# A change to a kernel

A Trainium2 kernel in Tile for eight cores. Each change is traced through the code before it is run; then its result is given, and at the end why.

## The inputs

From the reference program:

~~~python
kernel_name = 'mk_seq_preln_d1_jaxref_r4_5cbb7b'
_drawn_inputs = setup_float32
def setup_float32(seed: int=0):
    np.random.seed(seed)
    _w = jnp.asarray
    def _L0_attn_setup():
        import jax, jax.numpy as jnp
        import numpy as np
        B, S, E = (2, 1024, 256)
        H = 16
        W = 64
        def _chunk3(x):
            prev = jnp.pad(x[:, :-1], ((0, 0), (1, 0), (0, 0), (0, 0), (0, 0)))
            nxt = jnp.pad(x[:, 1:], ((0, 0), (0, 1), (0, 0), (0, 0), (0, 0)))
            return jnp.stack([prev, x, nxt], axis=-1)
        key = jax.random.key(0)
        ks = jax.random.split(key, 4)
        hs = jax.random.normal(ks[0], (B, S, E), jnp.float32)
        def lin(k):
            kw, kb = jax.random.split(k)
            return (jax.random.normal(kw, (E, E), jnp.float32) * 0.02, jax.random.normal(kb, (E,), jnp.float32) * 0.02)
        Wq, bq = lin(ks[1])
        Wk, bk = lin(ks[2])
        Wv, bv = lin(ks[3])
        return {'hidden_states': hs, 'Wq': Wq, 'bq': bq, 'Wk': Wk, 'bk': bk, 'Wv': Wv, 'bv': bv}
    _L0_attn_in = _L0_attn_setup()
    def _L0_ffn_setup():
        import jax, jax.numpy as jnp
        import numpy as np
        D = 256
        H = 1024
        E = 8
        TOPK = 2
        CAP_F = 1.25
        key = jax.random.key(0)
        ks = jax.random.split(key, 6)
        sc = 0.02
        return {'x': jax.random.normal(ks[0], (4, 512, D), jnp.float32), 'Wg': jax.random.normal(ks[1], (D, E), jnp.float32) * sc, 'bg': jnp.zeros((E,), jnp.float32), 'W1': jax.random.normal(ks[2], (E, D, H), jnp.float32) * sc, 'W2': jax.random.normal(ks[3], (E, D, H), jnp.float32) * sc, 'W3': jax.random.normal(ks[4], (E, H, D), jnp.float32) * sc}
    _L0_ffn_in = _L0_ffn_setup()
    _d = {'L0_attn_hidden_states': _L0_attn_in['hidden_states'], 'L0_attn_Wq': _L0_attn_in['Wq'], 'L0_attn_bq': _L0_attn_in['bq'], 'L0_attn_Wk': _L0_attn_in['Wk'], 'L0_attn_bk': _L0_attn_in['bk'], 'L0_attn_Wv': _L0_attn_in['Wv'], 'L0_attn_bv': _L0_attn_in['bv'], 'L0_ffn_Wg': _L0_ffn_in['Wg'], 'L0_ffn_bg': _L0_ffn_in['bg'], 'L0_ffn_W1': _L0_ffn_in['W1'], 'L0_ffn_W2': _L0_ffn_in['W2'], 'L0_ffn_W3': _L0_ffn_in['W3']}
    _x0 = _d['L0_attn_hidden_states']
    _d['L0_attn_hidden_states'] = jax.random.normal(jax.random.fold_in(jax.random.key(0), 1), (32, 512, 256), dtype=_x0.dtype)
    del _x0
    return _d
def setup_float32(seed=0):
    import zlib
    import numpy as np
    out = dict(_drawn_inputs(seed))
    spreads = {'L0_ffn_bg': (0.0, 0.749)}
    factors = {'L0_attn_Wq': 8.0,
     'L0_attn_bq': 8.0,
     'L0_attn_Wk': 8.0,
     'L0_attn_bk': 200.0,
     'L0_attn_bv': 2.787,
     'L0_ffn_Wg': 3.457,
     'L0_ffn_W1': 3.033,
     'L0_ffn_W2': 3.0,
     'L0_ffn_W3': 2.999}
    for name, (base, spread) in spreads.items():
        noise = np.random.default_rng([zlib.crc32(name.encode()), seed]).standard_normal(out[name].shape)
        drawn = base * np.exp(spread * noise) if base else spread * noise
        out[name] = jnp.asarray(drawn.astype(out[name].dtype))
    for name, factor in factors.items():
        out[name] = (out[name] * factor).astype(out[name].dtype)
    return out
def setup_inputs():
    return {k: jnp.asarray(v).astype(jnp.bfloat16) for k, v in setup_float32(0).items()}
~~~

## The kernel

This version passes the check below. Parts that the changes do not touch are left out, as marked.

~~~python
from contextlib import ExitStack
from itertools import chain
import concourse.bass as bass
import concourse.tile as tile
from concourse import mybir
from concourse.libnrt import PhysicalAddress, logical_to_physical_core_id
from concourse.masks import make_identity
from concourse.replica_groups import get_dma_mask_from_physical
from concourse.kernels.custom_comms.mesh import (
    tile_mesh_alltoall_device,
)
BF = mybir.dt.bfloat16
F16 = mybir.dt.float16
F32 = mybir.dt.float32
I32 = mybir.dt.int32
U32 = mybir.dt.uint32
ALU = mybir.AluOpType
ACTF = mybir.ActivationFunctionType
AX = mybir.AxisListType
NSTEP = 4
NE = 8
CAP = 2560
EPS = 1e-5
T1 = 2
PHASES = ((0, 1), (1, T1))
NPASS = -(-(18 - 1 - T1) // T1)
HALF = 1024
VS = 4096
RW = 304
BIG = 65536.0
DEN_LO = 1e-20
DEN_HI = 1e30
REDO = 32
GROUPS = [list(range(8))]
def input_shard_spec():
    return {}
def bc(ap, shape):
    return ap.to_broadcast(shape)
class K:
    def __init__(self, tc, ins, outs):
        self.tc = tc
        self.nc = tc.nc
        self.ins = ins
        self.out = outs[0]
    def consts(self, pool, psum):
        nc, ins = self.nc, self.ins
        self.ident = pool.tile([128, 128], F16, name="ident")
        make_identity(nc, self.ident[:])
        self.identb = identb = pool.tile([128, 128], BF, name="identb")
        make_identity(nc, identb[:])
        ones = pool.tile([128, 128], F16, name="ones")
        nc.vector.memset(ones[:], 1.0)
        self.ones = ones
        self.c128 = pool.tile([128, 128], F16, name="c128")
        nc.vector.memset(self.c128[:], 1.0 / 128)
        def mask(name, pattern, base, cm, op):
            m = pool.tile([128, 128], F16, name=name)
            nc.gpsimd.affine_select(m[:], ones[:], pattern, op, 0.0, base=base, channel_multiplier=cm)
            return m
# ... lines 60 to 62 left out
        le16b = pool.tile([128, 128], F16, name="le16b")
# ... lines 64 to 68 left out
        self.m_eq = pool.tile([128, 128], F16, name="m_eq")
        nc.vector.tensor_copy(self.m_eq[:], tri_strict[:])
        self.m_all0 = pool.tile([128, 128], F16, name="m_all0")
        p0 = pool.tile([128, 1], F32, name="p0")
        self.p0 = p0
        pi = pool.tile([128, 1], I32, name="pi")
        nc.gpsimd.iota(pi[:], [[0, 1]], base=0, channel_multiplier=1)
        pb = pool.tile([128, 1], I32, name="pb")
# ... lines 77 to 79 left out
        self.m_pre = pool.tile([128, 128], F16, name="m_pre")
        nc.vector.tensor_scalar(self.m_pre[:], lt16[:], p0[:], None, ALU.mult)
        po = pool.tile([128, 1], I32, name="po")
        nc.vector.tensor_single_scalar(po[:], pi[:], 16, ALU.bitwise_and)
        modd = pool.tile([128, 1], F32, name="modd")
        nc.vector.tensor_single_scalar(modd[:], po[:], 0.0, ALU.not_equal)
        meven = pool.tile([128, 1], F32, name="meven")
        nc.vector.tensor_single_scalar(meven[:], po[:], 0.0, ALU.is_equal)
        self.modd, self.meven = modd, meven
        self.iota8 = pool.tile([128, 8], U32, name="iota8")
        nc.gpsimd.iota(self.iota8[:], [[1, 8]], base=0, channel_multiplier=0)
        nc.vector.tensor_single_scalar(self.base_loc[:], self.iota8[:], float(VS), ALU.mult)
        self.floor1 = pool.tile([128, 8], F32, name="floor1")
        nc.vector.tensor_single_scalar(self.floor1[:], self.base_loc[:], 128.0, ALU.add)
        i128 = pool.tile([128, 128], I32, name="i128")
        nc.gpsimd.iota(i128[:], [[1, 128]], base=0, channel_multiplier=0)
        self.iota128 = pool.tile([128, 128], F16, name="iota128")
        nc.vector.tensor_copy(self.iota128[:], i128[:])
        ih = pool.tile([128, 8, 3], I32, name="ih")
        nc.gpsimd.iota(ih[:], [[VS // 128, 8], [1, 3]], base=0, channel_multiplier=0)
        self.hlist = pool.tile([128, 24], F16, name="hlist")
        self.hlist0 = pool.tile([128, 24], F16, name="hlist0")
        nc.gpsimd.tensor_copy(self.hlist0[:], ih[:].rearrange("p a b -> p (a b)"))
        nc.gpsimd.tensor_copy(self.hlist[:], self.hlist0[:])
        ni = pool.tile([128, 16], I32, name="ni")
        nc.gpsimd.iota(ni[:], [[512, 4], [16, 4]], base=0, channel_multiplier=1)
        p48 = pool.tile([128, 1], I32, name="p48")
        nc.vector.tensor_single_scalar(p48[:], pi[:], 4, ALU.arith_shift_right)
        p48f = pool.tile([128, 1], F32, name="p48f")
        nc.vector.tensor_single_scalar(p48f[:], p48[:], 48.0, ALU.mult)
        self.nidx = pool.tile([128, 16], F32, name="nidx")
        nc.vector.tensor_scalar(self.nidx[:], ni[:], p48f[:], None, ALU.add)
        self.trash = [pool.tile([128, 1], F32, name=f"trash{ph}") for ph in range(2)]
        for ph in range(2):
            nc.vector.tensor_single_scalar(self.trash[ph][:], pi[:], float(HALF * (ph + 1)), ALU.add)
        self.mhalf = pool.tile([128, 4], F32, name="mhalf")
        nc.gpsimd.memset(self.mhalf[:], -0.5)
        cnt = pool.tile([128, 2], I32, name="cnt")
        nc.gpsimd.iota(cnt[:, 0:1], [[0, 1]], base=0, channel_multiplier=1)
        nc.gpsimd.iota(cnt[:, 1:2], [[0, 1]], base=127, channel_multiplier=-1)
        cf = pool.tile([128, 2], F32, name="cf")
        nc.vector.tensor_copy(cf[:], cnt[:])
        ge1 = pool.tile([128, 2], F32, name="ge1")
        nc.vector.tensor_single_scalar(ge1[:], cf[:], 63.5, ALU.is_lt)
        z1 = pool.tile([128, 2], F32, name="z1")
# ... lines 125 to 130 left out
        for i, nm in enumerate(["Wq", "Wk", "Wv"]):
            w = pool.tile([128, 2, 256], BF, name="wld", bufs=2)
            nc.scalar.dma_start(w[:], ins["L0_attn_" + nm][:, :].rearrange("(t p) d -> p t d", p=128))
            ps = psum.tile([128, 2, 256], BF, name="tp", tag="tp")
# ... lines 135 to 139 left out
            o = pool.tile([128, 2, 256], BF, name="wT" + nm)
# ... lines 141 to 146 left out
        bq16 = pool.tile([128, 2], BF, name="bq16")
        nc.scalar.dma_start(
            bq16[:], ins["L0_attn_bq"][:].rearrange("(t p) -> p t", p=128), allow_slow_non_contiguous=True
        )
        self.bq = pool.tile([128, 2], F32, name="bq")
        nc.vector.tensor_single_scalar(self.bq[:], bq16[:], 0.25, ALU.mult)
        bk16 = pool.tile([128, 2], BF, name="bk16")
        nc.scalar.dma_start(
            bk16[:], ins["L0_attn_bk"][:].rearrange("(t p) -> p t", p=128), allow_slow_non_contiguous=True
        )
        bk32 = pool.tile([128, 2], F32, name="bk32")
        nc.vector.tensor_single_scalar(bk32[:], bk16[:], -1.0, ALU.mult)
        hm = pool.tile([128, 8], F32, name="hm")
        nc.gpsimd.memset(hm[:], 1.0)
        hm2 = pool.tile([128, 8], F32, name="hm2")
        nc.gpsimd.affine_select(hm2[:], hm[:], [[-16, 8]], ALU.is_ge, 0.0, base=0, channel_multiplier=1)
        hm3 = pool.tile([128, 8], F32, name="hm3")
        nc.gpsimd.affine_select(hm3[:], hm2[:], [[16, 8]], ALU.is_ge, 0.0, base=15, channel_multiplier=-1)
        self.BKn = pool.tile([128, 2, 8], F16, name="BKn")
        for g in range(2):
            nc.vector.tensor_scalar(self.BKn[:, g, :], hm3[:], bk32[:, g:g + 1], None, ALU.mult)
        self.bv = pool.tile([128, 256], BF, name="bv")
        nc.scalar.dma_start(self.bv[:], ins["L0_attn_bv"][:].unsqueeze(0).to_broadcast([128, 256]))
        self.bg = pool.tile([128, 8], BF, name="bg")
        nc.scalar.dma_start(self.bg[:], ins["L0_ffn_bg"][:].unsqueeze(0).to_broadcast([128, 8]))
        self.Wg = pool.tile([128, 2, 8], BF, name="Wg")
        nc.scalar.dma_start(self.Wg[:], ins["L0_ffn_Wg"][:, :].rearrange("(k p) e -> p k e", p=128))
    def load_weights(self, pool, es):
        nc, ins = self.nc, self.ins
        for e in es:
            w1 = pool.tile([128, 2, 1024], BF, name=f"W1_{e}", bufs=1)
            nc.sync.dma_start(w1[:], ins["L0_ffn_W1"][e].rearrange("(k p) h -> p k h", p=128))
            w2 = pool.tile([128, 2, 1024], BF, name=f"W2_{e}", bufs=1)
            nc.sync.dma_start(w2[:], ins["L0_ffn_W2"][e].rearrange("(k p) h -> p k h", p=128))
            w3 = pool.tile([128, 8, 256], BF, name=f"W3_{e}", bufs=1)
            nc.sync.dma_start(w3[:], ins["L0_ffn_W3"][e].rearrange("(k p) d -> p k d", p=128))
            self.W1.append(w1)
            self.W2.append(w2)
            self.W3.append(w3)
    def rstd(self, pool, mv, tag):
        nc = self.nc
        ve = pool.tile([128, 4], F32, name="ve", tag=tag + "ve")
        nc.vector.tensor_single_scalar(ve[:], mv[:, :, 1], EPS, ALU.add)
        r = pool.tile([128, 4], F32, name="rs", tag=tag + "rs")
        nc.gpsimd.tensor_tensor(r[:], ve[:], self.mhalf[:], ALU.pow)
        nb = pool.tile([128, 4], F32, name="nb", tag=tag + "nb")
        nc.gpsimd.tensor_tensor(nb[:], mv[:, :, 0], r[:], ALU.mult)
        nc.gpsimd.tensor_scalar(nb[:], nb[:], -1.0, None, ALU.mult)
        return ve, r, nb
    def load_x(self, j):
        nc = self.nc
        x = self.ins["L0_attn_hidden_states"]
        xt = self.apool.tile([128, 4, 256], BF, name=f"xt{j}", bufs=1)
        nc.sync.dma_start(
            xt[:], x[bass.ds(self.pid + 8 * j, 1), :, :].rearrange("b (t p) d -> p (b t) d", p=128)
        )
        self.xt.append(xt)
    def norm1(self, j):
        nc, pool = self.nc, self.apool
        xt = self.xt[j]
        st = pool.tile([128, 4, 6], F32, name="st")
        mv = pool.tile([128, 4, 2], F32, name="mv")
        for h in range(2):
            for t in (2 * h, 2 * h + 1):
                nc.vector.bn_stats(st[:, t, :], xt[:, t, :])
            for t in (2 * h, 2 * h + 1):
                nc.vector.bn_aggr(mv[:, t, :], st[:, t, :])
# ... lines 214 to 217 left out
        xh = pool.tile([128, 4, 256], F16, name=f"xh{j % 3}", bufs=1)
        self.xh.append(xh)
        for t in range(4):
            nc.gpsimd.tensor_scalar(
                xh[:, t, :], xt[:, t, :], rs[:, t:t + 1], nb[:, t:t + 1], ALU.mult, ALU.add
            )
        yield
        yield
    def front(self, j, safe=False):
        nc, pool = self.nc, self.apool
        xt, xh = self.xt[j], self.xh[j]
        yield
        xT = pool.tile([128, 2, 576], F16, name="xT", bufs=1)
        tp = self.transposes(xh, self.pp, "pj")
        yield
        nc.vector.tensor_copy(xT[:, :, 0:512], tp[:])
        nc.vector.tensor_copy(xT[:, :, 512:576], xT[:, :, 0:64])
        yield
        QT = pool.tile([128, 2, 512], F16, name="QT")
        Kb = pool.tile([128, 2, 8, 2, 64], F16, name="Kb")
        pad = self.pad[j % 2]
        Vb = self.Vb[j % 2]
        self.fr.append((xt, QT, Kb, Vb, pad))
        for g in range(2):
            pss = []
            for W in (self.WqT, self.WkT):
                ps = self.pp.tile([128, 512], F32, name="pj", tag="pj")
# ... lines 245 to 250 left out
            Kr = pool.tile([128, 512], F16, name="Kr")
# ... lines 252 to 258 left out
        for w2 in range(2):
            pss = []
            for w in (2 * w2, 2 * w2 + 1):
                sh = w // 2
                ps = self.pp.tile([128, 2, 256], F32, name="pj", tag="pj")
                for ci in range(2):
                    c = 4 * (w % 2) + 2 * ci + sh
                    for k in range(2):
# ... lines 267 to 269 left out
                        )
                    nc.tensor.matmul(ps[:, ci, :], self.c128[:], self.bv[:], start=False, stop=True)
                pss.append(ps)
            yield
            for w, ps in zip((2 * w2, 2 * w2 + 1), pss):
                sh = w // 2
                for par in range(2):
                    lo = par * 64
                    c = 4 * (w % 2) + sh + par
                    src = ps[lo:lo + 64, :, :].rearrange("p c (r q d) -> p c r q d", q=2, d=16)[:, :, :, par, :]
                    copy = nc.scalar.copy
                    if c < 6:
                        copy(Vb[lo:lo + 64, c:c + 3:2, :, par * 17:par * 17 + 16], src)
                    else:
                        for ci in range(2):
                            copy(Vb[lo:lo + 64, (c + 2 * ci) % 8, :, par * 17:par * 17 + 16], src[:, ci])
            yield
        ps = self.pp.tile([128, 2, 16], F32, name="pj", tag="pj")
        for mi, m in ((0, 0), (1, 3)):
            for g in range(2):
                nc.tensor.matmul(
                    ps[:, mi, g * 8:(g + 1) * 8], QT[:, g, m * 128:(m + 1) * 128], self.BKn[:, g, :],
                    start=True, stop=True,
                )
        yield
# ... lines 295 to 299 left out
    def scores(self, j, g, k):
        nc = self.nc
        xt, QT, Kb, Vb, pad = self.fr[j]
        P = self.P[g]
        lo = 128 if k == 0 else 64
        hi = 384 if k == 3 else 448
        tiles = [self.psS.tile([128, 2, 512], F32, name=f"S{h}", tag=f"S{h}") for h in range(2)]
        for h in range(2):
            for ci in range(2):
# ... lines 309 to 314 left out
                for r in (2 * h, 2 * h + 1):
                    nc.tensor.matmul(
                        tiles[h][:, r % 2, base:base + (q1 - q0)],
                        Kb[r * 32:(r + 1) * 32, g, c, :, :],
                        QT[r * 32:(r + 1) * 32, g, q0:q1],
                        start=True,
                        stop=True,
                    )
            nc.scalar.activation(P[:, 2 * h:2 * h + 2, k, lo:hi], tiles[h][:, :, lo:hi], ACTF.Exp)
    def pv(self, j, g, m):
        nc, pool = self.nc, self.apool
        xt, QT, Kb, Vb, pad = self.fr[j]
        P = self.P[g]
        if g == 0 and m == 0:
            self.at.append(pool.tile([128, 4, 256], F32, name="at"))
            self.dn.append(pool.tile([128, 64], F32, name="dn"))
        po = self.po.tile([128, 136], F32, name="po", tag="po")
        for r in range(4):
            srcs = [(P[:, r, m, 128:256], 2 * m), (P[:, r, m, 256:384], 2 * m + 1)]
            if m > 0:
                srcs.append((P[:, r, m - 1, 384:512], 2 * m - 1))
            if m < 3:
                srcs.append((P[:, r, m + 1, 0:128], 2 * m + 2))
            for i, (l, c) in enumerate(srcs):
                nc.tensor.matmul(
                    po[:, r * 34:(r + 1) * 34], l, Vb[:, c, g * 4 + r, :], start=(i == 0), stop=(i == len(srcs) - 1)
                )
        self.evac = (j, g, m, po)
    def finish_pv(self):
        if self.evac is None:
            return
        nc, pool = self.nc, self.apool
        j, g, m, po = self.evac
        self.evac = None
        at, dn, pad = self.at[j], self.dn[j], self.fr[j][4]
        pov = po[:].rearrange("p (h d) -> p h d", d=17)
        rec = dn[:, (m * 2 + g) * 8:(m * 2 + g + 1) * 8]
        if m in (0, 3):
            den = pool.tile([128, 8], F32, name="den")
# ... lines 354 to 360 left out
        nc.vector.tensor_tensor(
            at[:, m, g * 128:(g + 1) * 128].rearrange("p (h d) -> p h d", d=16),
            pov[:, :, 0:16],
            rec.unsqueeze(2).to_broadcast([128, 8, 16]),
            ALU.mult,
        )
    def attention(self):
        nc, E = self.nc, mybir.EngineType
        with self.tc.manual_schedule(engines={E.PE, E.Activation, E.DVE, E.Pool}):
            self.evac = None
            for j in range(2):
                for _ in self.norm1(j):
                    pass
                if j == 0:
                    for _ in self.front(0):
                        pass
            self.load_weights(self.wts, range(NE - 1))
            nc.sync.dma_start(self.yy[0][HALF:HALF + 128, :], self.zt[:])
            for i in list(range(8)) + [16]:
                nc.sync.dma_start(self.yy[1][i * 128:(i + 1) * 128, :], self.zt[:])
            norms = chain(self.norm1(2), self.norm1(3))
            fronts, posts, i = [], [], 0
            def run(gens):
                return [p for p in gens if next(p, 0) is None]
            while i < 8 * NSTEP + 4:
                if i % 8 == 2 and i < 8 * NSTEP - 8:
                    fronts.append(self.front(i // 8 + 1))
                if i % 8 == 1 and 8 < i < 8 * NSTEP + 4:
                    posts.append(self.post(i // 8 - 1))
                self.finish_pv()
                posts, fronts = run(posts), run(fronts)
                if i < 8 * NSTEP:
                    j, r = divmod(i, 8)
                    self.scores(j, r // 4, r % 4)
                if 4 <= i < 8 * NSTEP + 4:
                    j, r = divmod(i - 4, 8)
                    self.pv(j, r // 4, r % 4)
# ... lines 398 to 403 left out
    def drain(self):
        while self.posts:
            self.posts = [p for p in self.posts if next(p, 0) is None]
    def transposes(self, src, pool, tag):
        nc = self.nc
        ps = pool.tile([128, 2, 512], F16, name="tp", tag=tag)
        for t in range(4):
            for k in range(2):
                nc.tensor.transpose(
                    ps[:, k, t * 128:(t + 1) * 128], src[:, t, k * 128:(k + 1) * 128], self.ident[:]
                )
        return ps
    def post(self, j):
        nc, pool = self.nc, self.apool
        last = j == NSTEP - 1
        xt, x1, dn = self.xt[j], self.at[j], self.dn[j]
        st = pool.tile([128, 4, 6], F32, name="st2")
        mv = pool.tile([128, 4, 2], F32, name="mv2")
        lag = 1 if last else 2
        for t in range(4 + lag):
# ... lines 424 to 427 left out
            if t < 4:
                nc.gpsimd.tensor_tensor(x1[:, t, :], x1[:, t, :], xt[:, t, :], ALU.add)
            if t < 3 + lag:
                yield
        ve, rs, nb = self.rstd(pool, mv, "b")
        snd = pool.tile([128, 4, RW], F16, name="snd")
# ... lines 434 to 442 left out
        gd = pool.tile([128, 2, 64], F32, name="gd")
        bad = pool.tile([128, 1], F32, name="bad")
        nc.vector.tensor_single_scalar(gd[:, 0, :], dn[:], 1.0 / DEN_HI, ALU.is_ge)
        nc.vector.scalar_tensor_tensor(gd[:, 1, :], dn[:], 1.0 / DEN_LO, gd[:, 0, :], ALU.is_le, ALU.mult)
        nc.vector.tensor_reduce(bad[:], gd[:, 1, :], AX.X, ALU.min)
        nc.vector.tensor_scalar(
# ... lines 449 to 456 left out
        xT = pool.tile([128, 2, 512], F16, name="x2T", bufs=1)
        tp = self.transposes(snd, self.po, "po")
        nc.vector.tensor_mul(mv[:, :, 1], ve[:], rs[:])
        nc.vector.tensor_copy(snd[:, :, 300:302], mv[:])
# ... lines 461 to 468 left out
        pg = self.po.tile([128, 4, 8], F32, name="pg", tag="po")
# ... lines 470 to 475 left out
        lg = pool.tile([128, 4, 8], F32, name="lg")
        nc.vector.tensor_tensor(lg[:], pg[:], self.bg[:].unsqueeze(1).to_broadcast([128, 4, 8]), ALU.add)
        mx = pool.tile([128, 4, 8], F32, name="mx")
        mi = pool.tile([128, 4, 8], U32, name="mi")
# ... lines 480 to 483 left out
        dv = pool.tile([128, 4], F32, name="dv")
# ... lines 485 to 492 left out
        th = pool.tile([128, 4], F32, name="th")
# ... lines 494 to 497 left out
        pc = self.po.tile([128, 5, 9], F32, name="pc", tag="po")
# ... lines 499 to 515 left out
        rcv = self.apool.tile([128, 4, RW], F16, name="rcv")
        tile_mesh_alltoall_device(
            self.tc, rcv[:], snd[:], "R (S p) t f -> S (R p) t f", replica_groups=GROUPS
        )
        if not last:
# ... lines 521 to 524 left out
        S = [128, 4, 8]
        pr = self.po.tile([128, 7, 9], F32, name="pr", tag="po")
        for t in range(4):
            for u in range(4):
                m = self.m_le if u < t else (self.m_eq if u == t else self.m_lt)
                nc.tensor.matmul(pr[:, t, 0:8], m[:], rcv[:, u, 256:264], start=(u == 0), stop=(u == 3))
        nc.tensor.matmul(pr[:, 5, :], self.m_pre[:], rcv[:, 0, 291:300], start=True, stop=True)
        for u in range(4):
            nc.tensor.matmul(pr[:, 4, 0:8], self.ones[:], rcv[:, u, 256:264], start=(u == 0), stop=(u == 3))
        nc.tensor.matmul(pr[:, 6, :], self.m_all0[:], rcv[:, 0, 291:300], start=True, stop=True)
        vals = self.vals[:, j]
        for a in range(2):
# ... lines 537 to 539 left out
        slot = pool.tile(S, F32, name="slot")
        gp = pool.tile([128, 8], F32, name="gp")
        seq = pool.tile(S, F32, name="seq")
# ... lines 543 to 549 left out
        prod = pool.tile([128, 2, 4, 8], F32, name="prod")
# ... lines 551 to 554 left out
        ia = pool.tile([128, 8], F32, name="ia")
        nc.vector.tensor_reduce(ia[:], prod[:].rearrange("p c t e -> p (c t) e"), AX.X, ALU.add)
        ii = pool.tile([128, 8], I32, name="ii")
        nc.vector.tensor_copy(ii[:], ia[:])
        hl = pool.tile([128, 2, 8], I32, name="hl")
# ... lines 560 to 570 left out
        pi = self.po.tile([128, 2, 24], F32, name="pi", tag="po")
# ... lines 572 to 577 left out
        for ph in range(0 if j < 2 else 1, 2):
            for t in range(4):
                nc.sync.dma_start(self.nview(self.xin[ph], j, t), rcv[:, t, 0:256])
        if j == 1:
            self.finish_route(0)
        ms = pool.tile([128, 4, 2], F32, name="ms")
        nc.vector.tensor_add(ms[:], rcv[:, :, 300:302], rcv[:, :, 302:304])
        res = pool.tile([128, 4, 256], BF, name="res", bufs=1)
# ... lines 586 to 589 left out
        for t in range(4):
            nc.sync.dma_start(self.nview(self.yy[j // 2], j, t), res[:, t, :])
    def invert(self, pool, pi, hf, vals):
        nc = self.nc
        eq = pool.tile([128, 8, 24], F16, name="eq")
# ... lines 595 to 598 left out
        oh = pool.tile([128, 8, 2, 24], F16, name="oh", bufs=1)
# ... lines 600 to 603 left out
        for i in range(8):
            ol = pool.tile([128, 128], F16, name="ol", bufs=8)
# ... lines 606 to 609 left out
    def nview(self, d, j, t):
        return d[j * 512:(j + 1) * 512, :].rearrange("(r t p) f -> t r p f", r=8, t=4)[t]
    def finish_route(self, ph):
        nc = self.nc
        i0, nt = PHASES[ph]
        n = NE * nt
        src = self.info[:].rearrange("p a (e i) -> p a e i", e=NE)[:, :, :, i0:i0 + nt]
        f = self.cst.tile([128, 2, NE, nt], F32, name=f"inf{ph}")
        nc.vector.tensor_copy(f[:], src)
        f2 = f[:].rearrange("p a e i -> p a (e i)")
        gidx = self.cst.tile([128, n], I32, name=f"gidx{ph}")
        didx = self.cst.tile([128, n], I32, name=f"didx{ph}")
        d = self.cst.tile([128, n], F32, name=f"d{ph}")
        z = self.cst.tile([128, n], F32, name=f"z{ph}")
        nc.vector.tensor_copy(gidx[:], f2[:, 0])
        nc.vector.tensor_single_scalar(z[:], f2[:, 1], 0.0, ALU.is_equal)
        nc.vector.tensor_scalar(d[:], f2[:, 0], -1.0, self.trash[ph][:], ALU.mult, ALU.add)
        nc.vector.tensor_mul(d[:], d[:], z[:])
        nc.vector.tensor_add(didx[:], d[:], f2[:, 0])
        self.idx[ph] = (gidx, didx, f2)
    def ffn(self, ph, e):
        nc, pool = self.nc, self.fpool
        i0, nt = PHASES[ph]
        N = nt * 128
        gidx, didx, inf = self.idx[ph]
        xr = pool.tile([128, nt, 256], F16, name="xr", tag=f"xr{ph}", bufs=3)
        for i in range(nt):
            nc.gpsimd.indirect_dma_start(
                xr[:, i, :],
                None,
                self.xin[ph][:, :],
                bass.IndirectOffsetOnAxis(ap=gidx[:, e * nt + i:e * nt + i + 1], axis=0),
            )
        ps = self.ptf.tile([128, 2, N], F16, name="ftp", tag="ftp")
        for i in range(nt):
            for k in range(2):
                nc.tensor.transpose(
                    ps[:, k, i * 128:(i + 1) * 128], xr[:, i, k * 128:(k + 1) * 128], self.ident[:]
                )
        XT = pool.tile([128, 2, N], F16, name="XT", tag=f"XT{ph}")
        nc.vector.tensor_copy(XT[:], ps[:])
        h = pool.tile([128, 8, N], BF, name="h", tag=f"h{ph}")
        U = 512 // N
        for u in range(8 // U):
            pa = self.pab.tile([128, U, N], F32, name="pa", tag="pa")
            pb = self.pab.tile([128, U, N], F32, name="pb", tag="pb")
            for p, W in ((pa, self.W1[e]), (pb, self.W2[e])):
                for v in range(U):
                    hh = u * U + v
                    for k in range(2):
                        nc.tensor.matmul(
                            p[:, v, :], W[:, k, hh * 128:(hh + 1) * 128], XT[:, k, :], start=(k == 0), stop=(k == 1)
                        )
            sl = pool.tile([128, U, N], F32, name="sl", tag="sl")
            nc.scalar.activation(sl[:], pa[:], ACTF.Silu)
            nc.vector.tensor_tensor(h[:, u * U:(u + 1) * U, :], sl[:], pb[:], ALU.mult)
        for i in range(nt):
            py = self.pyp.tile([128, 256], F32, name="py", tag="py")
            for hh in range(8):
                nc.tensor.matmul(
                    py[:], h[:, hh, i * 128:(i + 1) * 128], self.W3[e][:, hh, :], start=(hh == 0), stop=(hh == 7)
                )
            c = e * nt + i
            y = pool.tile([128, 256], BF, name="y", tag="y", bufs=4)
            nc.scalar.activation(y[:], py[:], ACTF.Copy, scale=inf[:, 1, c:c + 1])
            nc.gpsimd.indirect_dma_start(
                self.yy[ph][:, :],
                bass.IndirectOffsetOnAxis(ap=didx[:, c:c + 1], axis=0),
                y[:],
                None,
                compute_op=ALU.add,
            )
    def run(self):
        nc, tc = self.nc, self.tc
        self.pid = nc.sync.partition_id()
        with ExitStack() as outer:
            def sb(name, bufs=1, st=outer):
                return st.enter_context(tc.sbuf_pool(name=name, bufs=bufs))
            def pm(name, bufs=1, st=outer):
                return st.enter_context(tc.psum_pool(name=name, bufs=bufs))
            self.cst = cst = sb("cst")
            dram = outer.enter_context(tc.tile_pool(name="dram", bufs=1, space=bass.MemoryType.DRAM))
            self.xin = [dram.tile([HALF * (p + 1), 256], F16, name=f"xin{p}") for p in range(2)]
            self.yy = [dram.tile([HALF * (p + 1) + 128, 256], BF, name=f"yy{p}") for p in range(2)]
            self.hf = cst.tile([128, NSTEP, 2, 8], F32, name="hf")
            self.vals = cst.tile([128, NSTEP, 2, 4, 2], F16, name="vals")
            self.info = cst.tile([128, 2, 24], F32, name="info")
            self.idx = [None, None]
            self.base_loc = cst.tile([128, 8], F32, name="base_loc")
            self.base_glb = cst.tile([128, 9], F32, name="base_glb")
            nc.vector.memset(self.base_glb[:], 0.0)
            with tc.psum_pool(name="pt0", bufs=1) as pt0:
                self.consts(cst, pt0)
            self.zt = cst.tile([128, 256], BF, name="zt")
            nc.gpsimd.memset(self.zt[:], 0.0)
            with ExitStack() as mid:
                self.wts = sb("wts", 1, mid)
                self.W1, self.W2, self.W3 = [], [], []
                self.apool = sb("att", 2, mid)
                self.po = pm("po", 2, mid)
                with ExitStack() as inn:
                    ap1 = sb("att1", 1, inn)
                    self.psS, self.pp = pm("psS", 1, inn), pm("pp", 2, inn)
                    self.P = [ap1.tile([128, 4, 4, 512], BF, name=f"P{g}") for g in range(2)]
                    self.Vb = [ap1.tile([128, 8, 8, 34], F16, name=f"Vb{g}") for g in range(2)]
                    self.pad = [ap1.tile([128, 2, 16], F32, name=f"pad{g}") for g in range(2)]
                    for g in range(2):
                        nc.gpsimd.memset(self.P[g][:, :, :, 0:64], 0.0)
                        nc.gpsimd.memset(self.P[g][:, :, :, 448:512], 0.0)
                        nc.gpsimd.memset(self.Vb[g][:], 0.0)
                        nc.gpsimd.memset(self.Vb[g][0:64, :, :, 16:17], 1.0)
                        nc.gpsimd.memset(self.Vb[g][64:128, :, :, 33:34], 1.0)
                    self.xt, self.xh, self.fr, self.at, self.dn = [], [], [], [], []
                    for j in range(NSTEP):
                        self.load_x(j)
                    self.attention()
                with ExitStack() as inn:
                    self.ffn_pools(sb, pm, inn)
                    self.drain()
                    for e in range(NE):
                        self.ffn(0, e)
                    self.finish_route(1)
                    code = self.overflow()
                    for e in range(NE):
                        self.ffn(1, e)
                n = nc.values_load(code[0:1, 0:1], min_val=0, max_val=NPASS + REDO)
                with tc.If(n > 0):
                    with tc.If(n < REDO):
                        self.extra(n, sb, pm)
                    with tc.If(n >= REDO):
                        self.redo(sb, pm)
            with tc.sbuf_pool(name="fin", bufs=1) as fp:
                fa = fp.tile([128, 8, 4096], BF, name="fa")
                self.gather0(fa)
                ov = self.out.rearrange("b (t r p) d -> r (b t) (p d)", r=8, p=16)
                with tc.If(self.pid == 0):
                    for r in range(8):
                        nc.sync.dma_start(ov[r], fa[:, r, :])
    def ffn_pools(self, sb, pm, st):
        self.fpool = sb("ffn", 2, st)
        self.pab, self.ptf, self.pyp = pm("pab", 2, st), pm("ptf", 1, st), pm("pyp", 1, st)
        for w in (self.W1, self.W2, self.W3):
            del w[NE - 1:]
        self.load_weights(self.fpool, [NE - 1])
    def redo(self, sb, pm):
        nc, tc = self.nc, self.tc
        nc.vector.tensor_single_scalar(self.base_loc[:], self.iota8[:], float(VS), ALU.mult)
        nc.vector.memset(self.base_glb[:], 0.0)
        nc.vector.tensor_copy(self.hlist[:], self.hlist0[:])
        for i in range(8):
            nc.sync.dma_start(self.yy[1][i * 128:(i + 1) * 128, :], self.zt[:])
        self.xh, self.fr, self.at, self.dn = [], [], [], []
        with ExitStack() as inn:
            ap1 = sb("att2", 1, inn)
            self.spool = sb("safe", 2, inn)
            self.pp, self.psr = pm("pp", 2, inn), pm("psr", 2, inn)
            self.Vb = [ap1.tile([128, 8, 8, 34], F16, name=f"Vb{g}") for g in range(2)]
            self.pad = [ap1.tile([128, 2, 16], F32, name=f"pad{g}") for g in range(2)]
            self.Ps = [ap1.tile([128, 4, 128], BF, name=f"Ps{g}") for g in range(2)]
            self.nopad = ap1.tile([128, 2], F32, name="nopad")
            nc.vector.tensor_scalar(self.nopad[:], self.haspad[:], -1.0, 3e38, ALU.add, ALU.mult)
            for g in range(2):
                nc.gpsimd.memset(self.Ps[g][:, 0, 64:128], 0.0)
                nc.gpsimd.memset(self.Ps[g][:, 3, 0:64], 0.0)
                nc.gpsimd.memset(self.Vb[g][:], 0.0)
                nc.gpsimd.memset(self.Vb[g][0:64, :, :, 16:17], 1.0)
                nc.gpsimd.memset(self.Vb[g][64:128, :, :, 33:34], 1.0)
            for j in range(NSTEP):
                for gen in (self.norm1(j), self.front(j, True)):
                    for _ in gen:
                        pass
                self.safe_attention(j)
                for _ in self.post(j):
                    pass
        with ExitStack() as inn:
            self.ffn_pools(sb, pm, inn)
            for e in range(NE):
                self.ffn(0, e)
            self.finish_route(1)
            code = self.overflow()
            for e in range(NE):
                self.ffn(1, e)
        n = nc.values_load(code[0:1, 0:1], min_val=0, max_val=NPASS + REDO)
        self.extra(n & (REDO - 1), sb, pm)
    def extra(self, n, sb, pm):
        with ExitStack() as inn:
            self.ffn_pools(sb, pm, inn)
            with self.tc.For_i(0, n):
                self.extra_pass()
    def safe_attention(self, j):
        nc, pool = self.nc, self.spool
        xt, QT, Kb, Vb, pad = self.fr[j]
        mx = pool.tile([128, 4, 16], F32, name="smx")
        for m in range(4):
            c0, c1 = max(0, 2 * m - 1), min(8, 2 * m + 3)
            for g in range(2):
                for r in range(4):
                    rows, h = slice(r * 32, (r + 1) * 32), g * 8 + 2 * r
                    ps = self.psr.tile([128, c1 - c0, 2, 64], F32, name="sr", tag="sr")
                    nc.tensor.matmul(
                        ps[:].rearrange("p c q i -> p (c q i)"), QT[rows, g, m * 128:(m + 1) * 128],
                        Kb[rows, g, c0:c1, :, :].rearrange("p c q i -> p (c q i)"), start=True, stop=True,
                    )
                    for half in range(2):
                        hs = slice(half * 64, half * 64 + 64)
                        a0 = max(0, 2 * m - 1 + half) - c0
                        a1 = min(8, 2 * m + 2 + half) - c0
                        nc.vector.tensor_reduce(
                            mx[hs, m, h:h + 2], ps[hs, a0:a1].rearrange("p c q i -> p q c i"), AX.XY, ALU.max
                        )
        for i in range(2):
            pm = pool.tile([128, 16], F32, name="spm")
            nc.vector.tensor_scalar(pm[:], pad[:, i], self.nopad[:, i:i + 1], None, ALU.add)
            nc.vector.tensor_max(mx[:, 3 * i], mx[:, 3 * i], pm[:])
        nm = pool.tile([128, 2, 4, 16], BF, name="snm")
        nc.vector.tensor_single_scalar(nm[:, 0], mx[:], -1.0, ALU.mult)
        res = pool.tile([128, 4, 16], F32, name="sres")
# ... lines 827 to 833 left out
        self.at.append(self.apool.tile([128, 4, 256], F32, name="at"))
        self.dn.append(self.apool.tile([128, 64], F32, name="dn"))
        for m in range(4):
            for g in range(2):
                po = self.po.tile([128, 136], F32, name="po", tag="po")
                for r in range(4):
                    rows, h = slice(r * 32, (r + 1) * 32), g * 8 + 2 * r
                    L = pool.tile([128, 2, 2, 64], BF, name="sL")
                    nc.vector.tensor_copy(L[:], nm[:, :, m, h:h + 2].unsqueeze(3).to_broadcast([128, 2, 2, 64]))
                    P = self.Ps[r % 2]
                    ps = self.psr.tile([128, 4, 128], F32, name="sk", tag="sk")
                    cs = [(i, 2 * m - 1 + i) for i in range(4) if 0 <= 2 * m - 1 + i < 8]
                    for i, c in cs:
                        nc.tensor.matmul(
                            ps[:, i, :], Kb[rows, g, c, :, :], QT[rows, g, m * 128:(m + 1) * 128],
                            start=True, stop=False,
                        )
                        for a in range(2):
                            nc.tensor.matmul(
                                ps[:, i, :], L[:, a].rearrange("p q i -> p (q i)"), self.identb[:],
                                start=False, stop=(a == 1),
                            )
                    for i, c in cs:
                        lo, hi = (0, 64, 128)[i == 3:][0], 64 if i == 0 else 128
                        nc.scalar.activation(P[:, i, lo:hi], ps[:, i, lo:hi], ACTF.Exp)
                    for i, c in cs:
                        nc.tensor.matmul(
                            po[:, r * 34:(r + 1) * 34], P[:, i, :], Vb[:, c, g * 4 + r, :],
                            start=(i == cs[0][0]), stop=(i == cs[-1][0]),
                        )
                self.evac = (j, g, m, po)
                self.finish_pv()
    def overflow(self):
        nc, pool = self.nc, self.fpool
        ti = pool.tile([128, 3, NSTEP, 8], I32, name="ti", bufs=1)
        nc.vector.tensor_copy(ti[:, 0], self.hf[:, :, 0, :])
        nc.vector.tensor_single_scalar(ti[:, 1], ti[:, 0], 31, ALU.bitwise_and)
        tf = pool.tile([128, 2, NSTEP * 8], F32, name="tf", bufs=1)
        nc.vector.tensor_copy(tf[:, 0], ti[:, 1].rearrange("p j i -> p (j i)"))
        nc.vector.tensor_scalar(
            tf[:, 1].rearrange("p (j i) -> p j i", j=NSTEP), self.hf[:, :, 0, :], 256.0, -64.0, ALU.is_ge, ALU.mult
        )
        nc.vector.tensor_add(tf[:, 0], tf[:, 0], tf[:, 1])
        hit = pool.tile([128, NPASS], F16, name="hit", bufs=1)
        junk = pool.tile([128, NSTEP * 8], F32, name="junk", bufs=1)
        for p in range(NPASS):
            nc.vector.tensor_single_scalar(junk[:], tf[:, 0], 1 + T1 + T1 * p - 0.5, ALU.is_ge)
            with nc.allow_low_precision("counts up to 32"):
                nc.vector.tensor_reduce(hit[:, p:p + 1], junk[:], AX.X, ALU.max)
        ps = self.pyp.tile([128, NPASS], F32, name="po_hit", tag="py")
        nc.tensor.matmul(ps[:], self.ones[:], hit[:], start=True, stop=True)
        need = pool.tile([128, NPASS + 1], F32, name="need", bufs=1)
        nc.vector.tensor_single_scalar(need[:, 0:NPASS], ps[:], 0.5, ALU.is_ge)
        nc.vector.tensor_reduce(need[:, NPASS:], need[:, 0:NPASS], AX.X, ALU.add)
        bad = pool.tile([128, 1], F32, name="badg", bufs=1)
        nc.vector.tensor_scalar(bad[:], self.base_glb[:, 8:9], 0.5, float(REDO), ALU.is_ge, ALU.mult)
        over = self.cst.tile([128, 1], I32, name="over")
        nc.vector.tensor_add(over[:], need[:, NPASS:], bad[:])
        return over
    def extra_pass(self):
        nc, pool = self.nc, self.fpool
        nc.vector.tensor_single_scalar(self.hlist[:], self.hlist[:], float(T1), ALU.add)
        pi = self.pyp.tile([128, 2, 24], F32, name="pi2", tag="py")
        for j in range(NSTEP):
            self.invert(pool, pi, self.hf[:, j], self.vals[:, j])
            if j == 0:
                nc.vector.tensor_copy(self.info[:], pi[:])
            else:
                nc.vector.tensor_tensor(self.info[:], pi[:], self.info[:], ALU.add)
        self.finish_route(1)
        for e in range(NE):
            self.ffn(1, e)
    def gather0(self, fa):
        tc = self.tc
        lo = [y[0:HALF, :].rearrange("(p i) f -> p (i f)", p=64) for y in self.yy]
        hi = self.yy[1][HALF:2 * HALF, :].rearrange("(p i) f -> p (i f)", p=64)
        with tc.collective(replica_groups=GROUPS, shared_outs=[fa[:]], sems=1) as cc:
            for arm in tc.SwitchCoreId([mybir.EngineType.Pool], n=256):
                me = arm.logical % 8
                phys = [logical_to_physical_core_id(arm.logical - me + r, arm.node_id_4) for r in range(8)]
                masks = [get_dma_mask_from_physical(p, phys[0]) for p in phys]
                to = PhysicalAddress.from_phys(phys[0])
                cc.remote_dma_fused([
                    bass.RemoteDMATransfer(
                        dma_engine_mask=masks[me], srcs=lo, alu_op=1,
                        dsts=[bass.Dst(fa[0:64, me, :], rid=to.rid, pnc=to.pnc, write_sem=cc.sems[0].sem)],
                    )
                ])
                cc.remote_dma_fused([
                    bass.RemoteDMATransfer(
                        dma_engine_mask=masks[me], srcs=[hi], alu_op=0,
                        dsts=[bass.Dst(fa[64:128, me, :], rid=to.rid, pnc=to.pnc, write_sem=cc.sems[0].sem)],
                    )
                ])
                if me == 0:
                    cc.wait_inc(cc.sems[0], 2 * sum(m.bit_count() for m in masks), acquire=[fa[:]])
def kernel(tc, ins, outs):
    K(tc, ins, outs).run()
~~~

## The check

Each version is built for the chip and then run in the instruction-level simulator with its race detector on. The run must end, and the outputs must be finite and agree with the reference within bounds. A version can fail by a data race, a semaphore race, a deadlock, NaN or inf, wrong values, a read of memory that it has not written, or a refusal by the build. The simulator fills memory that was never written with NaN and refuses most reads of bytes that still belong to an earlier tile. Tile gives a tile its slot at its first write; tiles of one tag take their slots in the order in which the code first writes them, while other ready work may be reordered; a deadlock over slots is found when the kernel is built.

## Change 1, to the kernel above

~~~diff
--- before.py
+++ after.py
@@ -732,19 +732,54 @@
                     code = self.overflow()
                     for e in range(NE):
                         self.ffn(1, e)
-                n = nc.values_load(code[0:1, 0:1], min_val=0, max_val=NPASS + REDO)
-                with tc.If(n > 0):
+            n = nc.values_load(code[0:1, 0:1], min_val=0, max_val=NPASS + REDO)
+            with tc.If(n == 0, preferred_fallthrough_block=True) as cmp:
+                self.tail()
+            with cmp.Else():
+                with ExitStack() as again:
+                    self.wts = sb("wts2", 1, again)
+                    self.apool = sb("att3", 2, again)
+                    self.po = pm("po2", 2, again)
+                    self.W1, self.W2, self.W3 = [], [], []
+                    self.load_weights(self.wts, range(NE - 1))
                     with tc.If(n < REDO):
                         self.extra(n, sb, pm)
                     with tc.If(n >= REDO):
                         self.redo(sb, pm)
-            with tc.sbuf_pool(name="fin", bufs=1) as fp:
-                fa = fp.tile([128, 8, 4096], BF, name="fa")
-                self.gather0(fa)
-                ov = self.out.rearrange("b (t r p) d -> r (b t) (p d)", r=8, p=16)
-                with tc.If(self.pid == 0):
-                    for r in range(8):
-                        nc.sync.dma_start(ov[r], fa[:, r, :])
+                self.tail()
+    def tail(self):
+        nc, tc = self.nc, self.tc
+        with tc.sbuf_pool(name="fin", bufs=1) as fp:
+            fa = fp.tile([128, 8, 4096], BF, name="fa")
+            NQ = 4
+            with tc.collective(replica_groups=GROUPS, shared_outs=[fa[:]], sems=NQ) as cc:
+                for arm in tc.SwitchCoreId([mybir.EngineType.Pool], n=256):
+                    me = arm.logical % 8
+                    phys = [logical_to_physical_core_id(arm.logical - me + r, arm.node_id_4) for r in range(8)]
+                    masks = [get_dma_mask_from_physical(p, phys[0]) for p in phys]
+                    to = PhysicalAddress.from_phys(phys[0])
+                    for q in range(NQ):
+                        rows = slice(q * 512, (q + 1) * 512)
+                        cc.remote_dma_fused([
+                            bass.RemoteDMATransfer(
+                                dma_engine_mask=masks[me],
+                                srcs=[y[rows, :].rearrange("(p i) f -> p (i f)", i=16) for y in self.yy[q // 2:]],
+                                alu_op=1 - q // 2,
+                                dsts=[bass.Dst(
+                                    fa[32 * q:32 * q + 32, me, :], rid=to.rid, pnc=to.pnc, write_sem=cc.sems[q].sem
+                                )],
+                            )
+                        ])
+                    if me == 0:
+                        for q in range(NQ):
+                            cc.wait_inc(
+                                cc.sems[q], sum(m.bit_count() for m in masks), acquire=[fa[32 * q:32 * q + 32]]
+                            )
+            ov = self.out.rearrange("b (t r p) d -> (b t) r (p d)", r=8, p=16)
+            with tc.If(self.pid == 0):
+                for q in range(NQ):
+                    rows = slice(32 * q, 32 * q + 32)
+                    nc.sync.dma_start(ov[rows], fa[rows])
     def ffn_pools(self, sb, pm, st):
         self.fpool = sb("ffn", 2, st)
         self.pab, self.ptf, self.pyp = pm("pab", 2, st), pm("ptf", 1, st), pm("pyp", 1, st)
@@ -903,29 +938,5 @@
         self.finish_route(1)
         for e in range(NE):
             self.ffn(1, e)
-    def gather0(self, fa):
-        tc = self.tc
-        lo = [y[0:HALF, :].rearrange("(p i) f -> p (i f)", p=64) for y in self.yy]
-        hi = self.yy[1][HALF:2 * HALF, :].rearrange("(p i) f -> p (i f)", p=64)
-        with tc.collective(replica_groups=GROUPS, shared_outs=[fa[:]], sems=1) as cc:
-            for arm in tc.SwitchCoreId([mybir.EngineType.Pool], n=256):
-                me = arm.logical % 8
-                phys = [logical_to_physical_core_id(arm.logical - me + r, arm.node_id_4) for r in range(8)]
-                masks = [get_dma_mask_from_physical(p, phys[0]) for p in phys]
-                to = PhysicalAddress.from_phys(phys[0])
-                cc.remote_dma_fused([
-                    bass.RemoteDMATransfer(
-                        dma_engine_mask=masks[me], srcs=lo, alu_op=1,
-                        dsts=[bass.Dst(fa[0:64, me, :], rid=to.rid, pnc=to.pnc, write_sem=cc.sems[0].sem)],
-                    )
-                ])
-                cc.remote_dma_fused([
-                    bass.RemoteDMATransfer(
-                        dma_engine_mask=masks[me], srcs=[hi], alu_op=0,
-                        dsts=[bass.Dst(fa[64:128, me, :], rid=to.rid, pnc=to.pnc, write_sem=cc.sems[0].sem)],
-                    )
-                ])
-                if me == 0:
-                    cc.wait_inc(cc.sems[0], 2 * sum(m.bit_count() for m in masks), acquire=[fa[:]])
 def kernel(tc, ins, outs):
     K(tc, ins, outs).run()
~~~

### Trace

1. The diff, hunk by hunk.
 - `n = nc.values_load(code[0:1, 0:1], ...)` moves out of the `with ExitStack() as mid` block. It reads `over`, a `cst` tile.
 - `tc.If(n > 0)` becomes `tc.If(n == 0, ...)` holding `self.tail()`, with an `Else` that opens `wts2`, `att3` and `po2`, resets `W1`, `W2`, `W3`, reloads seven experts, holds the `extra` and `redo` arms, and then calls `self.tail()`.
 - `tail` replaces the `fin` block and `gather0`. It has four semaphores in place of one, four fused remote transfers in place of two, one wait per quarter, and output DMAs by partition quarter in place of by `r`.
 - `gather0` is removed.

2. Is the gather geometry still right? `yy[0]` has 1152 rows and `yy[1]` has 2176.
 - For q=0, `rows` is 0:512 and `self.yy[0:]` gives two sources with `alu_op` 1. With `i=16` each source is [32, 4096] and the destination is `fa[0:32, me, :]`, also [32, 4096].
 - For q=1, rows 512:1024 go to partitions 32:64, again from both sources.
 - For q=2, `self.yy[1:]` is one source with `alu_op` 0, and rows 1024:1536 go to partitions 64:96.
 - For q=3, rows 1536:2048 go to 96:128.
 - The removed code put rows 0:1024 of both buffers, 16 to a partition, on 0:64, and rows 1024:2048 of `yy[1]` on 64:128. The placement is identical, and the trash rows from 1024 (`yy[0]`) and 2048 (`yy[1]`) stay out.

3. Do the semaphore counts match? In the removed code one semaphore took two transfers from each of eight senders, and the wait was `2 * sum(m.bit_count() ...)`. Now `cc.sems[q]` takes one transfer from each sender, and the wait is `sum(m.bit_count() ...)`. For q=0 and for q=3 alike, only the eight transfers of that quarter can raise that semaphore, and only their full total satisfies the wait. One semaphore per quarter also avoids the mixing of partial completions that the Trainium skill's DMA page warns of. Every quarter's `acquire` names exactly the 32 partitions it wrote, and the four together cover `fa`.

4. Is the output DMA right? `out` is [32, 512, 256]. The pattern `b (t r p) d -> (b t) r (p d)` with r=8, p=16 gives t=4, so `ov` is [128, 8, 4096]. `ov[rows]` and `fa[rows]` are both [32, 8, 4096]. The old pattern had `r` first and wrote `fa[:, r, :]`. The new one only exchanges the axes, so element (partition, r, column) goes to the same address. Each (b t) row on the DRAM side is one contiguous run of 8 x 4096 elements, and dim 0 on the SBUF side steps one partition. The pattern is legal.

5. Could a collective inside an `If` be the problem? `redo` calls `post`, which calls `tile_mesh_alltoall_device`, and `redo` was already under two `If`s, so a collective in a conditional is built by the passing version too. The two copies of `tail` have their own `fa`. Cores taking different arms would be a worry, since `need` in `overflow` counts from the core's own `hf`. On the drawn inputs this needs some core to overflow. CAP is 2560 per expert, about 320 per core after the exchange, against three tiles of 128, which is 384. A nonzero `n` looks unlikely, though the lines that form `hf` are left out.

6. Does `code` live long enough? `over = self.cst.tile(...)` belongs to the outer stack, so a `values_load` after `mid` closes reads a live tile. The yy buffers, `zt`, `ident`, `hf`, `vals`, `idx` and `iota8` also sit in `cst` or `dram`. The attributes `wts`, `apool` and `po` are rebound to new pools. `W1` to `W3` are reset and loaded with seven entries, and `ffn_pools` deletes from index 7 and appends the eighth, as before. Those names close.

7. What else do the conditional arms read that was allocated in `mid`?
 - `redo` resets `self.xh, self.fr, self.at, self.dn` to empty lists. `self.xt` is not among them.
 - It then runs `norm1(j)`, whose printed lines are `xt = self.xt[j]` and `nc.vector.bn_stats(st[:, t, :], xt[:, t, :])`. `front` takes `self.xt[j]` as well, and `post` adds it with `nc.gpsimd.tensor_tensor(x1[:, t, :], x1[:, t, :], xt[:, t, :], ALU.add)`.
 - The four tiles came from `load_x`: `xt = self.apool.tile([128, 4, 256], BF, name=f"xt{j}", bufs=1)`, with `apool` then the pool `att`, entered on `mid`.
 - In the old code `redo` ran inside `mid`, so `att` was open. Now `mid` has exited, `att` is closed, and its space is available to `wts2` and `att3`. Seven experts of weights at 12 KiB per partition, 84 KiB in all, are written into `wts2` before `redo`.

8. Does any line reload `xt` for the second use? `load_x` is called only in the loop above `self.attention()`, before the first pass. `redo` is printed whole and contains no `load_x`. For j=0, j=2 and j=3 alike, the read in `norm1` addresses a tile of a closed pool. Nothing closes this suspicion.

9. Does it matter if the arm is never taken? `DEN_LO` and `DEN_HI` bound the fast softmax at 1e-20 and 1e30. The drawn scores probably remain inside, so at run time `n` is probably 0 and `redo` is skipped. The simulator would then not meet the stale read. The build, however, traces the Python body of every arm whatever `n` will be. It must place reads of `xt0` to `xt3` after their pool was closed and after later pools took the space. A tile's release depends on all its accessors, and here accessors follow the reuse. The builder must either reject an access to a released tile, find a cycle over the space, or let it through silently.

10. Space and neighbours: `att3` carries no `xt` tiles, so the `Else` arm needs no more SBUF than the old nested arms. `fa` is 64 KiB per partition and opens after `again` or `mid` closes. No PSUM growth is seen.

11. Weighing. The gather, its counts and its output layout are sound, and on the inputs the common path is `n == 0`. The firm fault is the use of `self.xt` in `redo` after `att` is closed. It is met when the kernel is built, before any run. The likeliest form is a refusal by the builder for a tile used past its pool. A cycle over the space is second. A silent acceptance, with the arm never run, would leave a pass.

Verdict before the run: the build refuses it (chance of passing: 36 in 100).

### Result

The version deadlocked.

~~~text
concourse.bass_interp.DeadlockException: Deadlock detected!
Core 0, ins I-3861, BassTilePoolBoundary (release boundary of pool att) from kernel.py::705 deadlocked waiting for instruction I-10412, InstTensorTensor from kernel.py::429 to complete in instruction I-3861
Core 0, ins I-3861, BassTilePoolBoundary (release boundary of pool att) from kernel.py::705 deadlocked waiting for instruction I-9485, InstTensorScalarPtr from kernel.py::221 to complete in instruction I-3861
Core 0, ins I-3861, BassTilePoolBoundary (release boundary of pool att) from kernel.py::705 deadlocked waiting for instruction I-8354, InstTensorScalarPtr from kernel.py::221 to complete in instruction I-3861
Core 0, ins I-3861, BassTilePoolBoundary (release boundary of pool att) from kernel.py::705 deadlocked waiting for instruction I-8131, InstTensorTensor from kernel.py::429 to complete in instruction I-3861
Core 0, ins I-3861, BassTilePoolBoundary (release boundary of pool att) from kernel.py::705 deadlocked waiting for instruction I-9466, InstBNStats from kernel.py::211 to complete in instruction I-3861
Core 0, ins I-3861, BassTilePoolBoundary (release boundary of pool att) from kernel.py::705 deadlocked waiting for instruction I-9470, InstBNStats from kernel.py::211 to complete in instruction I-3861
Core 0, ins I-3861, BassTilePoolBoundary (release bound
~~~

## Trying a fix

Steps 7 and 8 found it. The release boundary of `att` waits for I-9466 and I-9470 (line 211), I-9485 and I-8354 (221), I-10412 and I-8131 (429), the readers of `xt`; the message is cut. The repair must give `redo` its own `xt` tiles, in `att3`.

~~~diff
--- before.py
+++ after.py
@@ -794,5 +794,7 @@
         for i in range(8):
             nc.sync.dma_start(self.yy[1][i * 128:(i + 1) * 128, :], self.zt[:])
-        self.xh, self.fr, self.at, self.dn = [], [], [], []
+        self.xt, self.xh, self.fr, self.at, self.dn = [], [], [], [], []
+        for j in range(NSTEP):
+            self.load_x(j)
         with ExitStack() as inn:
             ap1 = sb("att2", 1, inn)
~~~

Every later `self.xt[j]` then names a tile of `att3`, so nothing after `mid` holds `att` open. The four tiles add 8 KiB per partition, which the passing version also held in `redo`. Risks are another tile of `mid` behind a left-out line, the dynamic-address loads inside nested conditionals, and the two copies of the collective in `tail`, which the deadlock may have hidden. Every other printed use closes, so a pass is likelier than not. Chance of passing: 77 in 100.

The patched version passed the check.

The run confirms that the patched version builds and that its checked path gives right values. It does not show that `redo` computes rightly, and the patched version was not run on a chip. The patch cures the fault and gives up only four reloads in `redo`. "The repair must give" is too strong: an outer pool could hold `xt`. "Every other printed use closes" guesses at `self.haspad`, assigned in left-out lines. Cores that differ in `n` remain a worry for `tail`.

## Why change 1 failed

A pool's release waits for every access to its tiles, later ones included; the message shows this rule. It makes a cycle when such an access is placed behind the release, likely by pools that follow it. Before the change `redo` was traced inside `mid`, so `att` was released only after the last read of `xt`. Emptying the list alone would not do: `load_x` allocates four tiles from the open `att3`, and because it appends, the emptied list is what makes `self.xt[j]` name them.

On a chip. The build stops while the instructions are being ordered, so no program exists and nothing reaches a chip.

The trace in hindsight. Steps 7 and 8 hold. Step 9 even noted that "accessors follow the reuse" and that a tile's release depends on all its accessors. Step 11 then ranked a refusal by the builder first and the cycle second, calling it "a cycle over the space", without following the release. A release that waits for all accessors cannot finish before an instruction placed behind it. That points to a deadlock, and the check's own text says slot deadlocks are found at build time. The chance of passing, 36, left too much room for silent acceptance.

Step 10 counted the absence of `xt` from `att3` only as space, though it is the other side of the fault: the patched version loads four `xt` tiles there and passed. The estimate in steps 5 and 9 that `n` is probably 0 has no bearing on this fault, because the arm is traced whatever `n` becomes.

To carry over. When a change moves a block out of the scope of a Tile pool, list every tile that the block still reads or writes, those kept on `self` included, and check that each comes from a pool still open there. An access left behind to a tile of the closed pool makes the old pool's release wait for code that follows it, even in an arm the inputs never take.
